# A change to a kernel

A Trainium2 kernel in raw Bass. Each change is traced through the code before it is run; then its result is given, and at the end why.

## The inputs

From the reference program:

~~~python
kernel_name = 'mk_gnn_resnorm_d4_gnn_r8_03eb74'
~~~

The reference program's inputs, by name, type and shape:

~~~text
x: float32 [1250, 1024]
src: int32 [21250]
dst: int32 [21250]
edge_type_8: int32 [21250]
L0_gnn_W: float32 [1024, 1024]
L0_gnn_b: float32 [1024]
L1_gnn_W_self0: float32 [1024, 1024]
L1_gnn_W_neigh0: float32 [1024, 1024]
L1_gnn_b0: float32 [1024]
L1_gnn_W_self1: float32 [1024, 1024]
L1_gnn_W_neigh1: float32 [1024, 1024]
L1_gnn_b1: float32 [1024]
L2_gnn_rms_w: float32 [1024]
L2_gnn_W_down: float32 [1024, 256]
L2_gnn_Wl: float32 [256, 256]
L2_gnn_Wr: float32 [256, 256]
L2_gnn_att: float32 [4, 64]
L2_gnn_W_up: float32 [256, 1024]
L3_gnn_weight: float32 [8, 1024, 1024]
L3_gnn_root: float32 [1024, 1024]
L3_gnn_bias: float32 [1024]
L3_gnn_w_gate: float32 [2048, 1024]
L3_gnn_b_gate: float32 [1024]
~~~

## The kernel

This version passes the check below. Parts that the changes do not touch are left out, as marked.

~~~python
from contextlib import ExitStack
import concourse.bass as bass
from concourse import mybir
F32 = mybir.dt.float32
F32R = mybir.dt.float32r
F16 = mybir.dt.float16
I32 = mybir.dt.int32
ALU = mybir.AluOpType
ACT = mybir.ActivationFunctionType
AX = mybir.AxisListType
N = 1250
D = 1024
NT = 10
EP = 128
ET = 167
E_LAST = 41
NREL = 8
# ... lines 18 to 47 left out
TILES = GROUPS * GT
NPAD = TILES * 128
# ... lines 50 to 64 left out
        self.h, self.step, self.n, self.at, self.total = h, step, 0, {}, 0
    def tick(self, *key):
        self.n += self.step
        self.at[key] = self.n
        return self.h, self.step
# ... lines 70 to 96 left out
    def wait_ge(self, h, v):
        if v > self.seen.get(h, 0):
            self.seen[h] = v
            self.e.wait_ge(h, v)
# ... lines 101 to 112 left out
def program(nc, x, xt, src, dst, ety, w0, b0, ws0, wn0, bb0, ws1, wn1, bb1, rmsw, wdown, wl, wr, att, wup, wupt,
            wslab, wroot, bias, wgx, wgu, bgate, out):
    ctx = ExitStack()
    with ctx:
        def at(name, shape, dt, kb):
            return nc.alloc_sbuf_tensor_at(name, shape, dt, offset=BASE + int(kb * KB))
        def dram(name, shape, dt=F32):
            return nc.dram_tensor(name, shape, dt, kind="Internal").ap()
        T0 = [dram(f"T0_{i}", (TPAD, N)) for i in range(3)]
        CT = dram("CT", (128, 80))
        PT = dram("PT", (NPAD, 4), I32)
        GI = dram("GI", (1, GROUPS), I32)
        OH = dram("OH", (GROUPS, 128, GT, 128), F16)
        YD = dram("YD", (NREL * N, D))
        X3 = dram("X3", (N, D))
        ZX = dram("ZX", (N, D))
        EM = dram("EM", (TPAD, N * 4))
        X1 = dram("X1", (N, D))
        X2 = dram("X2", (N, D))
        HD = dram("HD", (N, D))
        ZD = dram("ZD", (N, D))
        BD = dram("BD", (N + 1, N))
        XL = dram("XL", (N, 256))
        XR = dram("XR", (N, 256))
        UD = dram("UD", (NBR, N, D))
        VD = dram("VD", (NBR, 2, 128, D))
        signals = []
        def steps(name):
            s = Signal(ctx.enter_context(nc.semaphore(name)))
            signals.append(s)
            return s
        def landed(name):
            s = Signal(ctx.enter_context(nc.semaphore(name)), 16)
            signals.append(s)
            return s
        P, V, A, G = steps("tensor_done"), steps("vector_done"), steps("scalar_done"), steps("gpsimd_done")
        edges, edges_to, t0_fill0, b_in = landed("edges"), landed("edges_to"), landed("t0_fill0"), landed("b_in")
        paced = [landed(f"paced{i}") for i in range(2)]
        em_fill, t0_add = landed("em_fill"), [landed(f"t0_add{i}") for i in range(3)]
        ct_out, ct_in, pt_fill, pt_put, gi_out = landed("ct_out"), landed("ct_in"), landed("pt_fill"), landed("pt_put"), landed("gi_out")
        recs_in, oh_out = landed("recs_in"), [landed(f"oh_out{i}") for i in range(2)]
        oh_in, rows_y = [landed(f"oh_in{i}") for i in range(NOH)], [landed(f"rows_y{i}") for i in range(NGB)]
        slab_in, bd_out = [landed(f"slab_in{i}") for i in range(6)], landed("bd_out")
        x_in, x1_out = [landed(f"x_in{i}") for i in range(NX)], [landed(f"x1_out{i}") for i in range(NX)]
        w_in, t_out = [landed(f"w_in{i}") for i in range(2)], [landed(f"t_out{i}") for i in range(5)]
        t_in, h_in = [landed(f"t_in{i}") for i in range(5)], [landed(f"h_in{i}") for i in range(NL)]
        z_in, x2_out = [landed(f"z_in{i}") for i in range(NZ)], [landed(f"x2_out{i}") for i in range(NZ)]
        rf_in, vf_out = [landed(f"rf_in{i}") for i in range(6)], [landed(f"vf_out{i}") for i in range(3)]
        up_in = landed("up_in")
        ww_in = [[landed(f"ww_in{layer}{i}") for i in range(2)] for layer in range(2)]
        wd_in, wlr_in, xl_out, ed_out = landed("wd_in"), landed("wlr_in"), landed("xl_out"), landed("ed_out")
        slab_w, u_out = [landed(f"slab_w{i}") for i in range(6)], [landed(f"u_out{i}") for i in range(NU)]
        u_in, v_in = [landed(f"u_in{i}") for i in range(NUB)], [landed(f"v_in{i}") for i in range(2)]
        y_out, x3_out = [landed(f"y_out{i}") for i in range(NYB)], [landed(f"x3_out{i}") for i in range(2)]
        rows_in, em_put = [landed(f"rows_in{i}") for i in range(NG)], landed("em_put")
        dg_in = landed("dg_in")
        em_in, cg_in = [landed(f"em_in{i}") for i in range(3)], landed("cg_in")
        wu_in, x2_in, bg_in = landed("wu_in"), landed("x2_in"), landed("bg_in")
        sx_in = landed("sx_in")
        late_in, zx_out = [landed(f"late_in{i}") for i in range(NLW)], [landed(f"zx_out{i}") for i in range(NZX)]
        xr_in = [landed(f"xr_in{i}") for i in range(3)]
        zx_in, out_put = [landed(f"zx_in{i}") for i in range(3)], [landed(f"out_put{i}") for i in range(3)]
        psum = Banks([ctx.enter_context(nc.psum_tensor(f"ps{i}", [128, 512], F32)) for i in range(8)], P.h)
        ident = at("ident", [128, 128], F32, 0)
        lmask = at("lmask", [128, 128], F32, 0.5)
        zero_w = at("zero_w", [128, N], F32, 200.46875)
        bc = at("bc", [128, D], F32, 3)
        ei = at("ei", [EP, 3, ET], I32, 7)
        cnt = at("cnt", [EP, 2, ET], F32, 9)
        adr = at("adr", [EP, 2, ET], I32, 10.375)
        cg = at("cg", [EP, ET], F32, 9)
        dg = at("dg", [128, NT], F32, 17.96875)
        ef = at("ef", [EP, 3, ET], F32, 11.75)
        key = at("key", [EP, 2, ET], F32, 13.75)
        dup = at("dup", [EP, 2, ET], F32, 15.125)
        tt = [at(f"tt{i}", [128, 256], F32, 11.75 + i) for i in range(5)]
        trash_i = at("trash_i", [128, 2], I32, 17.5)
        trash = at("trash", [128, 2], F32, 17.53125)
        onesf = at("onesf", [128, 2], F32, 17.59375)
        rw = at("rw", [128, 8], F32, 17.625)
        brel = at("brel", [128, 8], F32, 17.65625)
        bg = at("bg", [128, 8], F32, 17.6875)
        ident16 = at("ident16", [128, 128], F16, 17.71875)
        deg = at("deg", [128, 10], F32, 17.96875)
        dis = at("dis", [128, 10], F32, 18.03125)
        dinv = at("dinv", [128, 10], F32, 18.09375)
        rms = at("rms", [128, 10], F32, 18.15625)
        t10 = at("t10", [128, 10], F32, 18.21875)
        mvb = at("mvb", [128, NT, 2], F32, 18.28125)
        rsd = at("rsd", [128, NT], F32, 18.375)
        vpe = at("vpe", [128, NT], F32, 18.4375)
        nmr = at("nmr", [128, NT], F32, 18.5)
        stb = at("stb", [128, NT, 4, 6], F32, 18.5625)
        O = 19.5
        eqj = at("eqj", [EP, 8, EP], F16, O + 186.25)
        wt = at("wt", [128, 8, D], F32, O + 40)
# ... lines 209 to 319 left out
        which = [at(f"which{i}", [128, GT, 128], F16, 1 + i) for i in range(2)]
# ... lines 321 to 328 left out
        on = [at(f"on{i}", [128, D], F32, O + 136 + 4 * i) for i in range(3)]
# ... lines 330 to 340 left out
        def tensor(pe):
# ... lines 342 to 370 left out
            def counts(c):
                if c == 0:
                    psum.take("ct", b=3)
                    w.wait_ge(*psum.empty("ct"))
                w.wait_ge(*V("cells", c))
                for m, t in enumerate(COUNTED[c]):
                    i = pe.matmul(psum.at("ct")[:, 0:80], cell_a[:, m, :], cell_b[:, m, :], start=(t == 0), stop=(t == ET - 1))
                i.then_inc(*P.tick("ct", c))
# ... lines 379 to 759 left out
        def vector(dve):
# ... lines 761 to 776 left out
            def equal_keys(n, ts, s):
# ... lines 778 to 798 left out
                dve.tensor_tensor(adr[:, n, s], ef[:, n, s], key[:, n, s], ALU.add).then_inc(*V.tick("adr", n, ts[-1]))
# ... lines 800 to 806 left out
            def low_fold(q):
# ... lines 808 to 810 left out
                dve.tensor_reduce(out=wmx[:, q:q + 1], in_=rf[q % 6][:, :], axis=AX.X, op=ALU.max,
# ... lines 812 to 820 left out
            def cells():
# ... lines 822 to 828 left out
                dve.tensor_copy(adr[:, 1, :], at_).then_inc(*V.tick("cells"))
# ... lines 830 to 833 left out
            def cell_hot(c):
# ... lines 835 to 840 left out
                else:
                    w.wait_ge(*P("ct", c - 1))
# ... lines 843 to 847 left out
            def one_over_counts():
                w.wait_ge(*P("ct", len(COUNTED) - 1))
                dve.tensor_scalar(out=shares[:, :], in0=psum.at("ct")[:, 0:80], scalar1=1.0, scalar2=None, op0=ALU.max).then_inc(
                    *psum.taken_out(V, "ct"))
                w.wait_ge(*V.now())
                dve.reciprocal(shares[:, :], shares[:, :]).then_inc(*V.tick("shares"))
            def sources():
                dve.tensor_reduce(out=own[:, :], in_=ident[:, :].rearrange("p (m b) -> p m b", m=4), axis=AX.X,
# ... lines 856 to 914 left out
            dve.tensor_reduce(out=deg[:, :], in_=dgp[:, :, :], axis=AX.X, op=ALU.add).then_inc(*V.tick())
# ... lines 916 to 927 left out
            dve.tensor_reduce(out=smx[:, 0:NBR], in_=wmx[:, :].rearrange("p (r q) -> p r q", r=NBR), axis=AX.X,
                              op=ALU.max).then_inc(*V.tick("wmx"))
            for k in range(NT):
# ... lines 931 to 939 left out
                if k == 4:
                    for f in vf_out:
                        w.wait_ge(*f("last"))
                if k == 8:
                    w.wait_ge(*ct_out("ct"))
# ... lines 945 to 972 left out
            def largest_piece(layer, j):
                w.wait_ge(*ww_in[layer][j % 2](j))
                dve.tensor_reduce(out=wm[:, layer, j:j + 1], in_=ww_[layer][j % 2][:, :, :], axis=AX.XY, op=ALU.max,
                                  apply_absolute_value=True).then_inc(*V.tick("wm", layer, j))
            def largest_of(layer):
                w.wait_ge(*V.now())
                dve.tensor_reduce(out=wl_[:, layer, 0:2], in_=wm[:, layer, :].rearrange("p (n j) -> p n j", n=2), axis=AX.X,
                                  op=ALU.max).then_inc(*V.tick("wl", layer))
            def largest_over_rows(layer):
                w.wait_ge(*P("wl", layer))
                dve.tensor_reduce(out=wl_[0:2, layer, 2:3], in_=psum.at("wl", layer)[0:2, 0:128], axis=AX.X, op=ALU.max).then_inc(
# ... lines 984 to 1077 left out
            def finish_inner(q, i):
# ... lines 1079 to 1082 left out
                if NT * q + i >= 5:
                    w.wait_ge(*t_out[a]("h", NT * q + i - 5))
# ... lines 1085 to 1089 left out
            def edge_places(q, i):
                if (q, i) == (0, 0):
                    dve.tensor_copy(cell[:, :], adr[:, 1, :]).then_inc(*V.tick())
# ... lines 1093 to 1136 left out
                    dve.tensor_tensor_scan(gend[:, :], grp[:, :], grp[:, :], 0.0, ALU.add, ALU.max).then_inc(*V.tick())
                    w.wait_ge(*V.now())
                    dve.tensor_tensor(gbeg[:, :], gend[:, :], grp[:, :], ALU.subtract).then_inc(*V.tick())
                    w.wait_ge(*V.now())
                    dve.scalar_tensor_tensor(out=offs[:, :], in0=gbeg[:, :], scalar=512.0, in1=offs[:, :], op0=ALU.mult,
                                             op1=ALU.add).then_inc(*V.tick())
                    w.wait_ge(*V.now())
                    dve.tensor_tensor(offs[:, 1:NT], offs[:, 1:NT], rank[:, 0:NT - 1, ET - 1], ALU.subtract).then_inc(*V.tick())
                    w.wait_ge(*V.now())
                    dve.tensor_scalar(out=offs[:, :], in0=offs[:, :], scalar1=-1.0, scalar2=None, op0=ALU.add).then_inc(*V.tick())
                elif (q, i) == (1, 1):
                    w.wait_ge(*V.now())
                    dve.tensor_tensor(rank[:, :, :], rank[:, :, :], offs[:, :, None].broadcast_to([EP, NT, ET]), ALU.add).then_inc(
                        *V.tick())
                elif (q, i) == (1, 2):
                    w.wait_ge(*V.now())
                    dve.tensor_tensor(rank[:, :, :], rank[:, :, :], member[:, :, :], ALU.mult).then_inc(*V.tick())
                elif (q, i) == (1, 3):
                    w.wait_ge(*V.now())
                    dve.tensor_reduce(out=e_pos[:, :], in_=rank[:, :, :].rearrange("p i t -> p t i"), axis=AX.X, op=ALU.add).then_inc(
                        *V.tick())
                elif (q, i) == (1, 4):
                    w.wait_ge(*V.now())
                    dve.tensor_scalar(out=e_tmp[:, :], in0=e_pos[:, :], scalar1=-63.5, scalar2=None, op0=ALU.add).then_inc(*V.tick())
                    whole(e_tmp[:, :], 128.0)
                    dve.tensor_scalar(out=e_tmp[:, :], in0=e_tmp[:, :], scalar1=float(1 - 128 * TILES), scalar2=None,
                                      op0=ALU.mult).then_inc(*V.tick())
                    w.wait_ge(*V.now())
                    dve.scalar_tensor_tensor(out=place[:, :], in0=e_pos[:, :], scalar=float(TILES), in1=e_tmp[:, :], op0=ALU.mult,
                                             op1=ALU.add).then_inc(*V.tick())
                elif (q, i) == (1, 5):
                    dve.tensor_tensor(past[:, :, :], step[0:1, 0:GROUPS, None].broadcast_to([1, GROUPS, NT]),
                                      gend[0:1, None, :].broadcast_to([1, GROUPS, NT]), ALU.is_ge).then_inc(*V.tick())
                    w.wait_ge(*V.now())
                    dve.tensor_reduce(out=tile_f[:, :], in_=past[:, :, :], axis=AX.X, op=ALU.add).then_inc(*V.tick())
                    w.wait_ge(*V.now())
                    dve.tensor_scalar(out=tile_i[:, :], in0=tile_f[:, :], scalar1=float(NT - 1), scalar2=float(D), op0=ALU.min,
                                      op1=ALU.mult).then_inc(*V.tick("turns"))
                elif (q, i) == (2, 2):
                    w.wait_ge(*ct_in("ct"))
                    w.wait_ge(*V.now())
                    dve.tensor_copy(rec[:, :, 2], cnt[:, 1, :]).then_inc(*V.tick("rec"))
            def place_outer(q, i):
                if q == 3:
                    return zl[i][0:ROWS[i], 768:1024], z_in[i]("x1", i)
                a = (NT * q + i) % 5
                return tt[a][0:ROWS[i], :], t_in[a](q, i)
            def finish_outer(q, i):
                r, ps = ROWS[i], psum.at("so", 1, q, i)
                cq = slice(256 * q, 256 * q + 256)
                o, t = place_outer(q, i)
                w.wait_ge(*t)
                w.wait_ge(*b_in("bb1"))
                dve.tensor_tensor(o, o, bc[0:r, cq], ALU.add).then_inc(*V.tick())
                w.wait_ge(*P("so", 1, q, i))
                w.wait_ge(*V.now())
                dve.scalar_tensor_tensor(out=o, in0=ps[0:r, 0:256], scalar=und[0:r, 1, 0:1], in1=o, op0=ALU.mult,
                                         op1=ALU.add).then_inc(*V.tick())
                w.wait_ge(*V.now())
                dve.scalar_tensor_tensor(out=o, in0=ps[0:r, 256:512], scalar=dn[0:r, 1, i:i + 1], in1=o, op0=ALU.mult,
                                         op1=ALU.add).then_inc(*psum.taken_out(V, "so", 1, q, i))
                w.wait_ge(*V.now())
                dve.bn_stats(stb[0:r, i, q, :], o).then_inc(*V.tick("stats", q, i))
                if q == 3:
                    aggregate(i, 4)
                    for i0, i1 in ((0, 5), (5, 7), (7, NT)):
                        if i == i1 - 1:
                            rstd(dve, w, "rs2", i0, i1)
            w.wait_ge(*V("dinv"))
            for s in x1_out:
                w.wait_ge(*s("last"))
            w.wait_ge(*bd_out("bd"))
            for layer in range(2):
                low_weights(layer, 0, 0)
                if layer == 0:
                    split_x1(0)
                else:
                    turned_rows("hT", 0)
                for q in range(4):
# ... lines 1216 to 1232 left out
                    if layer == 0 and q == 0:
                        w.wait_ge(*P("bmx"))
                        dve.tensor_reduce(out=smx[0:NBR, NREL:], in_=psum.at("bmx")[0:NBR, 0:128], axis=AX.X, op=ALU.max).then_inc(
# ... lines 1236 to 1250 left out
                    for i in range(NT):
                        if layer == 0:
# ... lines 1253 to 1258 left out
                            if (q, i) == (1, 9):
                                w.wait_ge(*b_in("bb0"))
                                dve.tensor_reduce(out=wl_[:, 0, 3:4], in_=bc[:, :], axis=AX.X, op=ALU.max,
                                                  apply_absolute_value=True).then_inc(*V.tick())
                        else:
# ... lines 1264 to 1268 left out
                            if (q, i) == (0, 2):
                                w.wait_ge(*V.now())
                                dve.tensor_reduce(out=wdm[:, 0:1], in_=wd[:, :, :], axis=AX.XY, op=ALU.max,
                                                  apply_absolute_value=True).then_inc(*V.tick("wdm"))
                            if (q, i) == (1, 0):
                                w.wait_ge(*P("wdm"))
                                dve.tensor_reduce(out=wdm[0:1, 1:2], in_=psum.at("wdm")[0:1, 0:128], axis=AX.X, op=ALU.max).then_inc(
# ... lines 1276 to 1309 left out
            for s in x2_out:
                w.wait_ge(*s("last"))
# ... lines 1312 to 1315 left out
                dve.scalar_tensor_tensor(out=t[:, 1, :], in0=sw[q % 6][:, :], scalar=sbw[:, 0, q // 16:q // 16 + 1],
                                         in1=t[:, 0, :], op0=ALU.mult, op1=ALU.subtract).then_inc(*V.tick("slab", q))
            for q in range(4):
                low_slab(q)
            for i in range(NT):
                r, ps = ROWS[i], psum.at("xlr", i)
                w.wait_ge(*P("xlr", i))
                dve.tensor_scalar(out=xlx[0:r, i, :, 0:64], in0=ps[0:r, 0:256].rearrange("p (h d) -> p h d", h=4),
                                  scalar1=rms[0:r, i:i + 1], scalar2=None, op0=ALU.mult).then_inc(*V.tick())
                t = psum.taken_out(V, "xlr", i)
                V.at["xlr", i] = V.n
                dve.tensor_scalar(out=xrn[0:r, i, :], in0=ps[0:r, 256:512], scalar1=rms[0:r, i:i + 1], scalar2=None,
                                  op0=ALU.mult).then_inc(*t)
            w.wait_ge(*A("xd"))
            w.wait_ge(*wlr_in("atb"))
            for s in (*t_out, *t_in):
                w.wait_ge(*s("last"))
            for i0, i1 in ((0, 5), (5, 9), (9, 10)):
                r, m = ROWS[i0], i1 - i0
                zz_ = zg[0:r, i0:i1, :] if i1 < 10 else zg9[0:r, :, :]
                zf = zz_.rearrange("p m f -> p (m f)")
                w.wait_ge(*V.now())
                for i in range(i0, i1):
                    dve.tensor_tensor(zz_[:, i - i0, :].rearrange("p (h d) -> p h d", h=4), xlx[0:r, i, :, 0:64],
                                      xrn[0:r, i, :].rearrange("p (h d) -> p h d", h=4), ALU.add).then_inc(*V.tick())
                w.wait_ge(*V.now())
                dve.scalar_tensor_tensor(out=zf, in0=zf, scalar=0.2, in1=zf, op0=ALU.mult, op1=ALU.max).then_inc(*V.tick())
                w.wait_ge(*V.now())
                dve.tensor_tensor(zz_, zz_, atb[0:r, None, :].broadcast_to([r, m, 256]), ALU.mult).then_inc(*V.tick())
                w.wait_ge(*V.now())
                dve.tensor_reduce(out=ed[0:r, i0:i1, :].rearrange("p m h -> p (m h)"),
                                  in_=zz_.rearrange("p m (h d) -> p (m h) d", h=4), axis=AX.X, op=ALU.add).then_inc(*V.tick())
                w.wait_ge(*V.now())
                w.wait_ge(*A("dg"))
                t = V.tick("ed")
                for i in range(i0, i1):
                    V.at["ed", i] = V.n
                dve.tensor_tensor(ed[0:r, i0:i1, :], ed[0:r, i0:i1, :], dg[0:r, i0:i1, None].broadcast_to([r, m, 4]),
                                  ALU.add).then_inc(*t)
            w.wait_ge(*cg_in("cg"))
            dve.tensor_scalar(out=cg[:, :], in0=cg[:, :], scalar1=1.0, scalar2=None, op0=ALU.max).then_inc(*V.tick("cg"))
            for s in (*t_out, *t_in):
                w.wait_ge(*s("last"))
            for q in range(4, NS):
                low_slab(q)
            w.wait_ge(*V.now())
            dve.tensor_reduce(out=yscale[:, 0:1], in_=sbw[:, 1, :], axis=AX.X, op=ALU.max).then_inc(*V.tick())
            w.wait_ge(*V.now())
            dve.reciprocal(yscale[:, 1:2], yscale[:, 0:1]).then_inc(*V.tick("yscale"))
            def largest(j):
                w.wait_ge(*sx_in(j))
                dve.tensor_reduce(out=wmx2[:, j:j + 1], in_=sx[:, :], axis=AX.X, op=ALU.max,
                                  apply_absolute_value=True).then_inc(*V.tick("wmx2", j))
            for b, t0 in enumerate(range(0, ET, NB)):
                a, m = b % NG, min(NB, ET - t0)
                zl_, zr_, to = gl[a][:, 0:m, :], gr[a][:, 0:m, :], ee[:, t0:t0 + m, :].rearrange("p m h -> p (m h)")
                w.wait_ge(*rows_in[a](b))
                dve.tensor_tensor(zl_, zl_, zr_, ALU.add).then_inc(*V.tick())
                w.wait_ge(*V.now())
                dve.scalar_tensor_tensor(out=zr_.rearrange("p m f -> p (m f)"), in0=zl_.rearrange("p m f -> p (m f)"),
                                         scalar=0.2, in1=zl_.rearrange("p m f -> p (m f)"), op0=ALU.mult,
                                         op1=ALU.max).then_inc(*V.tick())
                w.wait_ge(*V.now())
                dve.tensor_tensor(zl_, zr_, atb[0:EP, None, :].broadcast_to([EP, m, 256]), ALU.mult).then_inc(*V.tick())
                w.wait_ge(*V.now())
                dve.tensor_reduce(out=to, in_=zl_.rearrange("p m (h d) -> p (m h) d", h=4), axis=AX.X,
                                  op=ALU.add).then_inc(*V.tick())
                w.wait_ge(*V.now())
                w.wait_ge(*A("cg"))
                dve.tensor_tensor(ee[:, t0:t0 + m, :], ee[:, t0:t0 + m, :], cg[:, t0:t0 + m, None].broadcast_to([EP, m, 4]),
                                  ALU.add).then_inc(*V.tick("ee", b))
                for q in range(NS, 16 * NBR):
                    if SPLIT_SLAB[q] == b:
                        low_slab(q)
                for j in PIECES[b]:
                    largest(j)
            w.wait_ge(*V.now())
            dve.tensor_reduce(out=smx[:, 0:2], in_=wmx2[:, :].rearrange("p (r q) -> p r q", q=16), axis=AX.X,
                              op=ALU.max).then_inc(*V.tick("smx"))
# ... lines 1395 to 1398 left out
            def maxima0(h):
                r = ROWS[0]
                w.wait_ge(*em_in[0](0))
                dve.tensor_reduce(out=mx[0:r, 0, h:h + 1], in_=eb[0][0:r, :, h], axis=AX.X, op=ALU.max,
                                  negate=True).then_inc(*V.tick("mx", 0, h))
            def maxima(i, part):
# ... lines 1405 to 1408 left out
                if part == 0:
                    w.wait_ge(*em_in[a](i))
# ... lines 1411 to 1413 left out
                else:
# ... lines 1415 to 1421 left out
                    dve.tensor_reduce(out=mx[0:r, a, :], in_=m3[0:r, :, :].rearrange("p s h -> p h s"), axis=AX.X, op=ALU.max,
# ... lines 1423 to 1435 left out
            for s in (xl_out, ed_out):
                w.wait_ge(*s("last"))
# ... lines 1438 to 1468 left out
            for s in em_in:
                w.wait_ge(*s("last"))
# ... lines 1471 to 1494 left out
            dve.tensor_reduce(out=smx[0:2, NREL:], in_=psum.at("smx")[0:2, 0:128], axis=AX.X, op=ALU.max).then_inc(
# ... lines 1496 to 1552 left out
            def add_sums(g):
# ... lines 1554 to 1556 left out
                for j in range(2):
                    to = sums[j][:, bass.ds(first, 512)]
# ... lines 1559 to 1618 left out
        def scalar(act):
# ... lines 1620 to 1666 left out
            for f in vf_out:
                f.at["last",] = f.n
# ... lines 1669 to 1695 left out
            for s in x1_out:
                s.at["last",] = s.n
# ... lines 1698 to 1734 left out
            def finish_inner(q, i):
# ... lines 1736 to 1740 left out
                t = t_out[a].tick("h", n)
                t_out[a].at["hd", i] = t_out[a].n
# ... lines 1743 to 1758 left out
            def finish_outer(q, i):
                r, a = ROWS[i], (NT * q + i) % 5
                if q < 3:
                    w.wait_ge(*psum.out["so", 1, q, i] if Signal.counted else V.now())
                    act.dma_start(ZD[128 * i:128 * i + r, 256 * q:256 * q + 256], tt[a][0:r, :]).then_inc(
                        *t_out[a].tick("z", q, i))
# ... lines 1765 to 1772 left out
            for s in x1_out:
                w.wait_ge(*s("last"))
# ... lines 1775 to 1793 left out
                        if (layer, q) > (0, 0) and i in (1, 4, 7):
                            fill_logits()
                    for i in range(NT):
                        if (layer, q) < (1, 3) and i in (1, 4, 7):
                            fill_logits()
                        if layer == 0:
                            finish_inner(q, i)
                        else:
                            finish_outer(q, i)
                            if (q, i) == (3, 1):
                                w.wait_ge(*V("wd"))
                                act.mul(wds[:, 0, :, :], wd[:, :, :], wdm[:, 3:4]).then_inc(*A.tick("wds"))
                        if i == 3 and q < 3:
                            high_weights(layer, 0, q + 1)
                    if q < 3:
                        high_weights(layer, 1, q + 1)
            for s in t_out:
                s.at["last",] = s.n
            w.wait_ge(*em_fill("em"))
            w.wait_ge(*V("wds"))
            for i in range(NT):
                turned_rows("x2T", i, True)
                if 3 <= i < 6:
                    normalise_x2(i + 4)
                if i == 1:
                    root_of(rms[:, :], vpe[:, :], V("rmsv"), "rms")
                for c, o in {6: ((0, 0), (0, 1), (1, 0), (1, 1)), 9: ((2, 0), (2, 1))}.get(i, ()):
                    c0, cn = CH[c]
                    w.wait_ge(*P("xd", c, o))
                    if c == 2:
                        w.wait_ge(*x2_out[7](7))
                    w.wait_ge(*pt_fill("pt"))
                    act.mul(xd[:, o, c0:c0 + cn], psum.at("xd", c, o)[:, 0:cn], wdm[:, 2:3]).then_inc(
                        *psum.taken_out(A, "xd", c, o))
            A.at["xd",] = A.n
            for s in x2_out:
                s.at["last",] = s.n
            def high_slab(q):
                if q == 0:
                    w.wait_ge(*pt_put("last"))
                elif q == 8:
                    w.wait_ge(*P("xlr", 9))
                elif q >= NS:
                    w.wait_ge(*P("slab", q - NS))
                w.wait_ge(*slab_w[q % 6](q))
                w.wait_ge(*V("sbw"))
                act.mul(sl[q % NS][:, 0, :], sw[q % 6][:, :], sbw[:, 0, q // 16:q // 16 + 1]).then_inc(*A.tick("slab", q))
            w.wait_ge(*P("xd", 2, 1))
            for q in range(4):
                high_slab(q)
            for i in range(NT):
                r = ROWS[i]
                w.wait_ge(*psum.out["xlr", i] if Signal.counted else V.now())
                act.dma_start(XL[128 * i:128 * i + r, :].rearrange("p (h d) -> p h d", h=4), xlx[0:r, i, :, 0:64]).then_inc(
                    *xl_out.tick())
                act.dma_start(XR[128 * i:128 * i + r, :], xrn[0:r, i, :]).then_inc(*xl_out.tick("last"))
            w.wait_ge(*dg_in("dg"))
            for r, c in ((128, slice(0, 9)), (98, slice(9, 10))):
                act.activation(dg[0:r, c], dg[0:r, c], ACT.Ln).then_inc(*A.tick("dg"))
            for i in range(NT):
                r, a0 = ROWS[i], 128 * i * (N + 1)
                w.wait_ge(*V("ed", i))
                act.dma_start(diag[a0:a0 + (r - 1) * (N + 1) + 1:N + 1, :], ed[0:r, i, :]).then_inc(*ed_out.tick("last"))
            w.wait_ge(*V("cg"))
            act.activation(cg[:, :], cg[:, :], ACT.Ln).then_inc(*A.tick("cg"))
            for s in t_out:
                w.wait_ge(*s("last"))
            for q in range(4, NS):
                high_slab(q)
            w.wait_ge(*xl_out("last"))
            def put_u(g, m):
                n, r, j, rm = sum(TALL[:g]) + m, g // 2, g % 2, ROWS[m]
                a, c = n % NU, slice(512 * j, 512 * j + 512)
                to = UD[r, 128 * m:128 * m + rm, c]
                w.wait_ge(*P("u", g, m))
                if n >= NU:
                    w.wait_ge(*u_out[a](n - NU))
                t = psum.taken_out(A, "u", g, m)
                act.mul(ue[a][0:rm, :], psum.at("u", g, m)[0:rm, :], sbw[0:rm, 2, r:r + 1]).then_inc(*t)
                w.wait_ge(*A.now())
                act.dma_start(to, ue[a][0:rm, :]).then_inc(*u_out[a].tick(n))
            def exponentials(i, h):
                r, a, n = ROWS[i], i % 3, (4 * i + h) % 6
                w.wait_ge(*em_in[a](i))
# ... lines 1878 to 1895 left out
            for s in u_out:
                s.at["last",] = s.n
# ... lines 1898 to 1975 left out
            for s in y_out:
                s.at["last",] = s.n
# ... lines 1978 to 1999 left out
            for s in y_out:
                w.wait_ge(*s("last"))
# ... lines 2002 to 2013 left out
            for s in zx_out:
                s.at["last",] = s.n
# ... lines 2016 to 2041 left out
        def gpsimd(pool):
            w = Waits(pool)
            pool.memset(ei[:, :, :], 0).then_inc(*G.tick("ei"))
            pool.memset(zero_w[:, :], 0.0).then_inc(*G.tick("zero_w"))
            pool.memset(ident[:, :], 0.0).then_inc(*G.tick("ident"))
            pool.memset(lmask[:, :], 1.0).then_inc(*G.tick("lmask"))
            w.wait_ge(*G("ident"))
            pool.affine_select(out=ident[:, :], in_=ident[:, :], compare_op=ALU.not_equal, fill=1.0, base=0,
                               pattern=[[-1, 128]], channel_multiplier=1).then_inc(*G.tick())
            w.wait_ge(*G("lmask"))
            pool.affine_select(out=lmask[:, :], in_=lmask[:, :], compare_op=ALU.is_gt, fill=0.0, base=0,
                               pattern=[[-1, 128]], channel_multiplier=1).then_inc(*G.tick())
            pool.iota(step_i[:, :], pattern=[[1, 64]], base=0, channel_multiplier=0).then_inc(*G.tick())
            pool.iota(wide_i[:, :], pattern=[[1, 128]], base=0, channel_multiplier=0).then_inc(*G.tick())
            pool.iota(trash_i[:, 0:1], pattern=[[0, 1]], base=N * N, channel_multiplier=1).then_inc(*G.tick())
            pool.iota(trash_i[:, 1:2], pattern=[[0, 1]], base=NREL * N * N, channel_multiplier=1).then_inc(*G.tick())
            pool.memset(onesf[:, :], 1.0).then_inc(*G.tick("const"))
            w.wait_ge(*V("ef"))
            for n, v in ((1, N), (2, NREL)):
                pool.affine_select(out=ef[:, n, :], in_=ef[:, n, :], compare_op=ALU.is_gt, fill=float(v),
                                   base=ET * (EP - 1) + E_LAST, pattern=[[-1, ET]], channel_multiplier=-ET).then_inc(
                    *G.tick("ef"))
            def add_counts(table, n, t, bound):
                flat = table.rearrange("a b -> (a b)").rearrange("(c d) -> c d", d=1)
                return pool.indirect_dma_start(
                    out=flat, out_offset=bass.IndirectOffsetOnAxis(ap=adr[:, n, t:t + 1], axis=0),
                    in_=cnt[:, n, t:t + 1], in_offset=None, bounds_check=bound, oob_is_err=True, compute_op=ALU.add)
            for t, n in enumerate(ORDER):
                if n == 0:
                    w.wait_ge(*t0_fill0("t0"))
                else:
                    w.wait_ge(*paced[0]("t0", n))
                    w.wait_ge(*paced[1]("t0", n))
                w.wait_ge(*t0_add[n].now())
                w.wait_ge(*V("adr", 0, min(t // 17 * 17 + 16, ET - 1)))
                add_counts(T0[n], 0, t, TPAD * N - 1).then_inc(*t0_add[n].tick(t))
# ... lines 2078 to 2100 stand in the diff
                cg_in.at["cg",] = cg_in.n
            w.wait_ge(*ct_out("ct"))
            w.wait_ge(*V("cells"))
            for t in range(ET):
                share(t)
            for t in range(ET):
                times(t)
            w.wait_ge(*V("rec"))
            w.wait_ge(*pt_fill("pt"))
            for t in range(ET):
                put_record(t)
            def put_logits(t):
                w.wait_ge(*V("ee", t // NB))
                w.wait_ge(*ed_out("last"))
                w.wait_ge(*em_put.now())
                pool.indirect_dma_start(
                    out=diag, out_offset=bass.IndirectOffsetOnAxis(ap=adr[:, 0, t:t + 1], axis=0),
                    in_=ee[:, t, :], in_offset=None, bounds_check=TPAD * N - 1, oob_is_err=True).then_inc(*em_put.tick("last"))
            w.wait_ge(*xl_out("last"))
            for t in range(ET):
                a, m = (t // NB) % NG, t % NB
                if t // NB >= NG:
                    w.wait_ge(*V("ee", t // NB - NG))
                for to, table, row in ((gl, XL, 0), (gr, XR, 1)):
                    pool.indirect_dma_start(
                        out=to[a][:, m, :], out_offset=None, in_=table,
                        in_offset=bass.IndirectOffsetOnAxis(ap=ei[:, row, t:t + 1], axis=0)).then_inc(
                        *rows_in[a].tick(t // NB))
                if t >= LAG:
                    put_logits(t - LAG)
            for t in range(ET - LAG, ET):
                put_logits(t)
            for g, (i, h) in enumerate(heads):
                if h == 3:
                    r = ROWS[i]
                    w.wait_ge(*em_in[i % 3](i))
                    if g >= 6:
                        w.wait_ge(*P("pt", *heads[g - 6], 2))
                    pool.tensor_copy(pb[g % 6][0:r, :], eb[i % 3][0:r, :, h]).then_inc(*G.tick("apart", i, h))
            w.wait_ge(*P("s9"))
            w.wait_ge(*V("s9"))
            w.wait_ge(*A("s9"))
            pool.iota(col_i[:, :], pattern=[[1, 128]], base=0, channel_multiplier=0).then_inc(*G.tick())
            w.wait_ge(*G.now())
            pool.tensor_copy(col[:, :], col_i[:, :]).then_inc(*G.tick())
            w.wait_ge(*G.now())
            w.wait_ge(*V("recs"))
            for g in range(GROUPS):
                a = g % 2
                if g >= 2:
# ... lines 2151 to 2157 left out
            for s in y_out:
                w.wait_ge(*s("last"))
            w.wait_ge(*P("y3", NREL - 1, 9, 1))
            for t in range(TILES):
# ... lines 2162 to 2164 left out
                pool.indirect_dma_start(
                    out=yg[a][:, :], out_offset=None, in_=YD, in_offset=bass.IndirectOffsetOnAxis(ap=recs_i[:, t, 0:1], axis=0),
                    bounds_check=NREL * N - 1, oob_is_err=False).then_inc(*rows_y[a].tick(t))
# ... lines 2168 to 2175 left out
        def sync(sp):
# ... lines 2177 to 2204 left out
            sp.dma_start(CT, shares[:, :]).then_inc(*ct_out.tick("ct"))
# ... lines 2206 to 2219 left out
            for u in range(30):
                k, n = u // 3, u % 3
                w.wait_ge(*t0_add[n]("last"))
# ... lines 2223 to 2261 left out
            def load_h(i):
# ... lines 2263 to 2267 left out
                for s in t_out:
                    w.wait_ge(s.h, s.at.get(("hd", i), 0))
                sp.dma_start(lt[a][0:ROWS[i], :], HD[128 * i:128 * i + ROWS[i], :]).then_inc(*h_in[a].tick(i))
            def x1_for(q, i):
                r, cq = ROWS[i], slice(256 * q, 256 * q + 256)
                if q == 3 and i == 0:
                    for m in range(NZ):
                        rm = ROWS[m]
                        if m == 0:
                            for a in range(4):
                                w.wait_ge(*t_out[a]("z", 2, 5 + a))
# ... lines 2279 to 2283 left out
                        for p in range(3):
                            w.wait_ge(*t_out[(NT * p + m) % 5]("z", p, m))
# ... lines 2286 to 2291 left out
                if n >= 5:
                    w.wait_ge(*t_out[a]("z", (n - 5) // NT, (n - 5) % NT))
                    w.wait_ge(*V("stats", (n - 5) // NT, (n - 5) % NT))
                else:
                    w.wait_ge(*t_out[a]("h", 35 + n))
                sp.dma_start(tt[a][0:r, :], X1[128 * i:128 * i + r, cq]).then_inc(*t_in[a].tick(q, i))
            load_weights(0, 0, 0)
            for s in x1_out:
                w.wait_ge(*s("last"))
# ... lines 2301 to 2305 left out
            for q in range(4):
                if q < 3:
                    load_weights(0, 0, q + 1)
                if q == 1:
                    w.wait_ge(*V("blank"))
                    sp.dma_start(PT.rearrange("(p a) f -> p a f", p=128), blank_i[:, :, :]).then_inc(*pt_fill.tick("pt"))
                if q == 2:
                    w.wait_ge(*V("turns"))
                    sp.dma_start(GI, tile_i[:, :]).then_inc(*gi_out.tick("gi"))
# ... lines 2315 to 2324 left out
                load_h(i)
            load_weights(1, 1, 0)
            sp.dma_start(rw[:, :], rmsw.rearrange("(k p) -> p k", p=128), allow_slow_non_contiguous=True).then_inc(*wd_in.tick())
            sp.dma_start(wd[:, :, :], wdown.rearrange("(k p) n -> p k n", p=128)).then_inc(*wd_in.tick("wd"))
            for q in range(4):
                for i in range(NT):
                    x1_for(q, i)
                    if i == 3 and q < 3:
                        load_weights(1, 0, q + 1)
                if q < 3:
                    load_weights(1, 1, q + 1)
            for s in t_in:
                s.at["last",] = s.n
            w.wait_ge(*P("so", 1, 3, 9))
            sp.dma_start(wlr[:, 0, :, :], wl.rearrange("(k p) n -> p k n", p=128)).then_inc(*wlr_in.tick())
            sp.dma_start(wlr[:, 1, :, :], wr.rearrange("(k p) n -> p k n", p=128)).then_inc(*wlr_in.tick())
            sp.dma_start(atb[:, :], att.rearrange("h d -> (h d)").rearrange("(a n) -> a n", a=1).broadcast_to(
                [128, 256])).then_inc(*wlr_in.tick("atb"))
            def load_slab(q):
                if q >= 6:
                    w.wait_ge(*V("slab", q - 6))
                sp.dma_start(sw[q % 6][:, :], wslab[q // 8, q % 8]).then_inc(*slab_w[q % 6].tick(q))
            def load_piece(j):
                if j > 0:
                    w.wait_ge(*V("wmx2", j - 1))
                if j < NMX:
                    sp.dma_start(sx[:, :], late[j // 8][j % 8]).then_inc(*sx_in.tick(j))
            for q in range(3):
                load_slab(q)
            w.wait_ge(*P("x2T", 5, 1))
            w.wait_ge(*x2_out[5](5))
            load_slab(3)
            load_slab(4)
            w.wait_ge(*P("x2T", 6, 1))
            w.wait_ge(*x2_out[6](6))
            load_slab(5)
            w.wait_ge(*P("xd", 2, 1))
            for s in x2_out:
                w.wait_ge(*s("last"))
            for s in (*t_out, pt_put):
                w.wait_ge(*s("last"))
            load_piece(0)
            w.wait_ge(*gi_out("gi"))
            sp.dma_start(recs_i[:, :, :], PT.rearrange("(p a) f -> p a f", p=128)).then_inc(*recs_in.tick())
            sp.dma_start(turns[:, :], GI).then_inc(*recs_in.tick("recs"))
            for b in range(LAST_B + 1):
                for q in range(6, 16 * NBR):
                    if SPLIT_SLAB[q - 6] == b:
                        load_slab(q)
                for j in PIECES[b]:
                    load_piece(j + 1)
            def load_logits(i):
                r, a = ROWS[i], i % 3
                if i >= 3:
                    w.wait_ge(*A("exp", i - 3, 3))
                sp.dma_start(eb[a][0:r, :, :], EM[128 * i:128 * i + r, :].rearrange("p (s h) -> p s h", h=4)).then_inc(
                    *em_in[a].tick(i))
            w.wait_ge(*V("ee", LAST_B))
            w.wait_ge(*em_put("last"))
            load_logits(0)
            w.wait_ge(*P("s8"))
            w.wait_ge(*V("s8"))
            w.wait_ge(*A("s8"))
            for s in (xl_out, ed_out, *u_out):
                w.wait_ge(*s("last"))
            for i in range(1, 3):
                load_logits(i)
            sp.dma_start(wu[:, :, :], wup.rearrange("(k p) n -> p k n", p=128)).then_inc(*wu_in.tick("wu"))
            for i in range(3, NT):
                load_logits(i)
            for s in em_in:
                s.at["last",] = s.n
            w.wait_ge(*A("exp", 7, 3))
            for i in (5, 6, 7, 8, 9, 0, 1, 2, 3, 4):
                if i == 9:
                    w.wait_ge(*A("exp", 8, 3))
                elif i == 0:
                    w.wait_ge(*A("exp", 9, 3))
                sp.dma_start(z3[i][0:ROWS[i], :], X2[128 * i:128 * i + ROWS[i], :]).then_inc(*x2_in.tick("x2"))
# ... lines 2404 to 2470 left out
            for s in zx_out:
                w.wait_ge(*s("last"))
# ... lines 2473 to 2537 left out
~~~

## The check

Each version is built for the chip and then run in the instruction-level simulator with its race detector on. The run must end, and the outputs must be finite and agree with the reference within bounds. A version can fail by a data race, a semaphore race, a deadlock, NaN or inf, wrong values, a read of memory that it has not written, or a refusal by the build. The simulator fills memory that was never written with NaN and refuses most reads of bytes that still belong to an earlier tile.

## Change 1, to the kernel above

~~~diff
--- before.py
+++ after.py
@@ -2078,23 +2078,23 @@
             for s in t0_add:
                 s.at["last",] = s.n
             def share(t):
-                if t >= 1:
-                    w.wait_ge(*ct_in("ct", t - 1))
+                if t >= 2:
+                    w.wait_ge(*ct_in("ct", t - 2))
                 pool.indirect_dma_start(
                     out=cnt[:, 1, t:t + 1], out_offset=None, in_=CT.rearrange("a b -> (a b)").rearrange("(c d) -> c d", d=1),
                     in_offset=bass.IndirectOffsetOnAxis(ap=adr[:, 1, t:t + 1], axis=0)).then_inc(*ct_in.tick("ct", t))
                 ct_in.at["ct",] = ct_in.n
             def put_record(t):
-                if t >= 1:
-                    w.wait_ge(*pt_put("last", t - 1))
+                if t >= 2:
+                    w.wait_ge(*pt_put("last", t - 2))
                 pool.indirect_dma_start(
                     out=PT, out_offset=bass.IndirectOffsetOnAxis(ap=place[:, t:t + 1], axis=0), in_=rec_i[:, t, :],
                     in_offset=None, bounds_check=NPAD - 1, oob_is_err=True).then_inc(*pt_put.tick("last", t))
                 pt_put.at["last",] = pt_put.n
             def times(t):
                 w.wait_ge(*bd_out("bd"))
-                if t >= 1:
-                    w.wait_ge(*cg_in("cg", t - 1))
+                if t >= 2:
+                    w.wait_ge(*cg_in("cg", t - 2))
                 pool.indirect_dma_start(
                     out=cg[:, t:t + 1], out_offset=None, in_=BD.rearrange("a b -> (a b)").rearrange("(c d) -> c d", d=1),
                     in_offset=bass.IndirectOffsetOnAxis(ap=adr[:, 0, t:t + 1], axis=0)).then_inc(*cg_in.tick("cg", t))
~~~

### Trace

1. The diff, in order.
   - `share(t)`: the guard moves from `t >= 1` with `ct_in("ct", t - 1)` to `t >= 2` with `ct_in("ct", t - 2)`. It gathers DRAM `CT` into SBUF `cnt[:, 1, t]` by `adr[:, 1, t]`.
   - `put_record(t)`: the same change on `pt_put`. It scatters `rec_i[:, t, :]` into DRAM `PT` by `place`.
   - `times(t)`: the same change on `cg_in`. It gathers `BD` into `cg[:, t]` by `adr[:, 0, t]`.

2. Values. `ct_in` is made by `landed`, so its step is 16, and `tick` does `self.n += self.step; self.at[key] = self.n`. Thus `("ct", t)` records 16(t+1). Before the change, DMA t waited for 16t, the total of everything issued so far, so one gather was in flight at a time. After it, DMA t waits for 16(t-1), while increments worth 16t have been issued.

3. First trips of `share`.
   - t=0: no `ct_in` wait, one DMA issued, total 16.
   - t=1: the guard `t >= 2` is false, so the second DMA is issued at once, total 32.
   - t=2: the wait is for 16. `Waits.wait_ge` emits it, since 16 exceeds the seen value 0.
   
   Can DMA 1 help meet it? Both are issued on the gpsimd queue and increment one semaphore. The Trainium skill's DMA page says that a DMA's 16 increments come from engines that finish independently, and that a later DMA's early completions can fill the count of an earlier one sharing its semaphore. Ten increments from DMA 0 and six from DMA 1 meet 16 with DMA 0 unfinished. So this wait can be met by different increments.

4. Middle and last trips. At t=83 the wait is for 82*16 = 1312, with 83*16 = 1328 issued. DMA 82 may be in flight, and its increments can stand in for those of DMA 81. At t=166 the wait is for 2640 with 2656 issued. The pattern holds on every trip from t=2.

5. Does something else order DMA t-1 behind t-2? Between trips of `share` no other instruction stands on the gpsimd engine. `w.wait_ge(*ct_out("ct"))` and `w.wait_ge(*V("cells"))` come once, before the loop. The same skill page says two DMAs on one engine or queue are not ordered in completion, so queue order does not help. The suspicion stands.

6. Is data wrong as well? Each gather writes its own column `cnt[:, 1, t]` and only reads `CT`. Vector reads `cnt[:, 1, :]` after `ct_in("ct")`, whose value is the final 167*16 = 2672, the sum of all increments. That consumer wait is full, so no stale column follows and these gathers do not overlap in bytes.

7. `times`: at t=2 the wait is for 16 with 32 issued on `cg_in`; the fault is the same. Columns of `cg` are distinct, and the printed wait `cg_in("cg")` before `tensor_scalar` on `cg` is the full 2672. The extra `bd_out("bd")` wait orders the producer of `BD`, not one gather of this loop behind another.

8. `put_record`: at t=2 the wait is for 16 on `pt_put` with 32 issued, so again partial increments of two DMAs can meet it. Two scatters into `PT` are now also unordered. Their rows come from `place` at run time and are meant to be distinct ranks; whether a checker treats the whole of `PT` as written by each cannot be settled from the printed lines. This comes later than `share`. The readers wait for `pt_put("last")`, a full total.

9. How do other shared semaphores compare? `put_logits` waits for `em_put.now()` and `add_counts` for `t0_add[n].now()`, each the full total before the next increment. `xl_out` and `ed_out` have several DMAs in flight, yet their printed waits take the final total. Those are not intermediate counts, so they do not show that the new form is harmless.

10. Deadlock or build refusal? Every new wait is for a smaller value that earlier issued DMAs reach, so no cycle arises. Shapes, operands and space are unaltered. The keys `("ct", t - 2)`, `("last", t - 2)` and `("cg", t - 2)` exist from t=2, as each trip ticks its own.

11. Weighing: the final sums protect the values, but the intermediate waits are ambiguous from the third trip of `share` onwards, in the program's structure and not only under rare timing. The possible scatter overlap in `PT` is later and less certain. The forecast is a semaphore race, first at `ct_in` value 16.

Verdict before the run: it fails with a semaphore race (chance of passing: 5 in 100).

### Result

The version failed with a semaphore race.

~~~text
SemaphoreRace: Pool (I-30791) waits for semaphore $115 ct_in >= 16, which can be met by Pool (I-30785) (incremented it to 16) and also by Pool (I-30788) (incremented it to 32): on hardware the wait may pass after either.
~~~

## Trying a fix

Steps 3, 7 and 8 already found this. The `ct_in >= 16` wait is trip 2 of `share`; I-30785 and I-30788 are trips 0 and 1, whose partial increments share $115. `cg_in` and `pt_put` repeat it. Two trips in flight need separate counts; one extra semaphore, `odd_trips`, serves all three loops.

~~~diff
--- before.py
+++ after.py
@@ -166,5 +166,5 @@
         y_out, x3_out = [landed(f"y_out{i}") for i in range(NYB)], [landed(f"x3_out{i}") for i in range(2)]
         rows_in, em_put = [landed(f"rows_in{i}") for i in range(NG)], landed("em_put")
-        dg_in = landed("dg_in")
+        dg_in, odd_trips = landed("dg_in"), landed("odd_trips")
         em_in, cg_in = [landed(f"em_in{i}") for i in range(3)], landed("cg_in")
         wu_in, x2_in, bg_in = landed("wu_in"), landed("x2_in"), landed("bg_in")
@@ -2079,24 +2079,33 @@
                 s.at["last",] = s.n
             def share(t):
+                s = odd_trips if t % 2 else ct_in
                 if t >= 2:
-                    w.wait_ge(*ct_in("ct", t - 2))
+                    w.wait_ge(*s("ct", t - 2))
+                if t == ET - 1:
+                    w.wait_ge(*odd_trips("ct", t - 1))
                 pool.indirect_dma_start(
                     out=cnt[:, 1, t:t + 1], out_offset=None, in_=CT.rearrange("a b -> (a b)").rearrange("(c d) -> c d", d=1),
-                    in_offset=bass.IndirectOffsetOnAxis(ap=adr[:, 1, t:t + 1], axis=0)).then_inc(*ct_in.tick("ct", t))
+                    in_offset=bass.IndirectOffsetOnAxis(ap=adr[:, 1, t:t + 1], axis=0)).then_inc(*s.tick("ct", t))
                 ct_in.at["ct",] = ct_in.n
             def put_record(t):
+                s = odd_trips if t % 2 else pt_put
                 if t >= 2:
-                    w.wait_ge(*pt_put("last", t - 2))
+                    w.wait_ge(*s("last", t - 2))
+                if t == ET - 1:
+                    w.wait_ge(*odd_trips("last", t - 1))
                 pool.indirect_dma_start(
                     out=PT, out_offset=bass.IndirectOffsetOnAxis(ap=place[:, t:t + 1], axis=0), in_=rec_i[:, t, :],
-                    in_offset=None, bounds_check=NPAD - 1, oob_is_err=True).then_inc(*pt_put.tick("last", t))
+                    in_offset=None, bounds_check=NPAD - 1, oob_is_err=True).then_inc(*s.tick("last", t))
                 pt_put.at["last",] = pt_put.n
             def times(t):
                 w.wait_ge(*bd_out("bd"))
+                s = odd_trips if t % 2 else cg_in
                 if t >= 2:
-                    w.wait_ge(*cg_in("cg", t - 2))
+                    w.wait_ge(*s("cg", t - 2))
+                if t == ET - 1:
+                    w.wait_ge(*odd_trips("cg", t - 1))
                 pool.indirect_dma_start(
                     out=cg[:, t:t + 1], out_offset=None, in_=BD.rearrange("a b -> (a b)").rearrange("(c d) -> c d", d=1),
-                    in_offset=bass.IndirectOffsetOnAxis(ap=adr[:, 0, t:t + 1], axis=0)).then_inc(*cg_in.tick("cg", t))
+                    in_offset=bass.IndirectOffsetOnAxis(ap=adr[:, 0, t:t + 1], axis=0)).then_inc(*s.tick("cg", t))
                 cg_in.at["cg",] = cg_in.n
             w.wait_ge(*ct_out("ct"))
~~~

Each wait now takes the full total issued on its own semaphore. Trip 166 is even and starts after trip 165 has landed, so each old final wait covers the odd trips too, and the next loop starts with `odd_trips` settled. One semaphore is added, which may exceed the supply. The larger risk is `put_record`: two scatters into `PT` remain unordered, harmless if `place` is distinct, but a checker may treat them as overlapping. A pass is more likely than not. Chance of passing: 69 in 100.

The patched version passed the check.

The run confirms the split in all three loops together, not each loop alone; the patched version was not run on a chip. The patch cures the fault: inside the loops every wait on `ct_in`, `cg_in`, `pt_put` and `odd_trips` takes the full total issued on its semaphore. Given up is the overlap of trips 165 and 166 in each loop, which keeps the consumers' single waits sufficient. One more semaphore fitted, and no race on `PT` was reported.

## Why change 1 failed

The message's rule is that different increments must not be able to meet one wait. An increment that the wait does not count is safe when ordered after the wait or after the counted increments; here it was ordered after neither. Before the change, each trip waited for everything issued so far. By the code, for the two gather loops the early pass breaks only the pacing; distinct columns and final totals protect the values. No chip run was made.

The trace in hindsight. Step 3 decided it, and step 5 ruled out queue order as a cover. Steps 4 and 6 hold too: t=83 waits for 1312 with 1328 issued, t=166 waits for 2640 with 2656 issued, and the data were rightly kept apart from the semaphore fault.

The same form on `cg_in` and `pt_put` (steps 7 and 8) is not in the message; the patched version splits both. Step 8's doubt about unordered scatters into `PT` is settled for the simulator only: the patched version still lets neighbouring scatters overlap, except the last two, and no race was reported. That their rows are distinct rests on lines left out.

To carry over. When a change lets a second DMA be issued before the first is waited for, check whether both increment one semaphore. If a wait's value is below the total already issued on it, and nothing else orders the extra increments, give each in-flight slot its own semaphore, or wait for the full total and give up the overlap. With separate semaphores the consumer can wait for the last value of each, or for a last DMA that was issued only after the other slot had landed.
